# A change to a kernel

A Trainium2 kernel in Tile for eight cores. Each change is traced through the code before it is run; then its result is given, and at the end why.

## The inputs

From the reference program:

~~~python
kernel_name = 'mk_adj_resnorm_d4_adj_r2_aa1e63'
~~~

The reference program's inputs, by name, type and shape, before any split over the cores:

~~~text
x: bfloat16 [2048, 256]
adj: bfloat16 [2048, 2048]
L0_gnn_W: bfloat16 [8, 256, 32]
L0_gnn_b: bfloat16 [8, 32]
L1_gnn_W: bfloat16 [256, 1024]
L1_gnn_a: bfloat16 [4, 512, 1]
L2_gnn_W1: bfloat16 [512, 256]
L2_gnn_b1: bfloat16 [256]
L2_gnn_W2: bfloat16 [512, 256]
L2_gnn_b2: bfloat16 [256]
L3_gnn_W: bfloat16 [256, 256]
~~~

## The kernel

This version passes the check below.

~~~python
import concourse.bass as bass
from concourse import mybir
from concourse.masks import make_identity
BF = mybir.dt.bfloat16
F32 = mybir.dt.float32
ACTF = mybir.ActivationFunctionType
ALU = mybir.AluOpType
AX = mybir.AxisListType
def input_shard_spec():
    return {"adj": (("core_a", "core_b", "hbm"), None)}
def kernel(tc, ins, outs):
    nc = tc.nc
    out = outs[0]
    groups = [list(range(8))]
    x, adj = ins["x"], ins["adj"]
    W0, b0 = ins["L0_gnn_W"], ins["L0_gnn_b"]
    W1, a1 = ins["L1_gnn_W"], ins["L1_gnn_a"]
    W2a, b2a, W2b, b2b = ins["L2_gnn_W1"], ins["L2_gnn_b1"], ins["L2_gnn_W2"], ins["L2_gnn_b2"]
    W3 = ins["L3_gnn_W"]
    with tc.sbuf_pool(name="sb", bufs=1) as sb, tc.sbuf_pool(name="wk", bufs=2) as wk, \
            tc.psum_pool(name="ps", bufs=1) as ps:
        def bank_a(shape, dt=F32):
            return ps.tile(shape, dt, name="pa", tag="a", bufs=4)
        def bank_t(shape, dt=BF):
            return ps.tile(shape, dt, name="pt", tag="t", bufs=2)
        def bank_y():
            return ps.tile([128, 256], F32, name="py", tag="y", bufs=2)
        adj_sb = sb.tile([128, 2, 2048], BF, name="adj_sb")
        x_all = sb.tile([128, 8, 2, 256], BF, name="x_all")
        x_own = sb.tile([128, 2, 256], BF, name="x_own")
        adjv = adj[:, :].rearrange("(p b) j -> p b j", b=2)
        xv = x[:, :].rearrange("(r p f) d -> p r f d", r=8, p=128)
        for g in range(4):
            nc.sync.dma_start(out=adj_sb[:, :, g * 512:(g + 1) * 512], in_=adjv[:, :, g * 512:(g + 1) * 512])
            nc.scalar.dma_start(out=x_all[:, 2 * g:2 * g + 2], in_=xv[:, 2 * g:2 * g + 2])
        W0_sb = sb.tile([128, 2, 8, 32], BF, name="W0_sb")
        for kc in range(2):
            nc.sync.dma_start(out=W0_sb[:, kc], in_=W0[:, kc * 128:(kc + 1) * 128, :].rearrange("h k e -> k h e"))
        pid = nc.sync.partition_id()
        nc.sync.dma_start(out=x_own[:], in_=x[bass.ds(pid * 256, 256), :].rearrange("(p f) d -> p f d", f=2))
        W1_sb = sb.tile([128, 2, 1024], BF, name="W1_sb")
        nc.scalar.dma_start(out=W1_sb[:], in_=W1[:, :].rearrange("(c k) n -> k c n", k=128))
        a16 = sb.tile([16, 128], BF, name="a16")
        nc.sync.dma_start(out=a16[:], in_=a1[:, :, :].flatten().rearrange("(q d) -> q d", d=128))
        bias = sb.tile([1, 3, 256], BF, name="bias")
        for n, bsrc in enumerate((b0[:, :].flatten(), b2a[:], b2b[:])):
            nc.sync.dma_start(out=bias[:, n], in_=bsrc.unsqueeze(0))
        W2a_sb = sb.tile([128, 4, 256], BF, name="W2a_sb")
        W2b_sb = sb.tile([128, 4, 256], BF, name="W2b_sb")
        W3_sb = sb.tile([128, 2, 256], BF, name="W3_sb")
        nc.scalar.dma_start(out=W2a_sb[:], in_=W2a[:, :].rearrange("(c k) n -> k c n", k=128))
        nc.scalar.dma_start(out=W2b_sb[:], in_=W2b[:, :].rearrange("(c k) n -> k c n", k=128))
        nc.scalar.dma_start(out=W3_sb[:], in_=W3[:, :].rearrange("(c k) n -> k c n", k=128))
        ident = sb.tile([128, 128], BF, name="ident")
        make_identity(nc, ident[:])
        identp = sb.tile([128, 2, 256], BF, name="identp")
        nc.vector.memset(identp[:], 0.0)
        for b in range(2):
            nc.vector.tensor_copy(identp[:, b, b * 128:(b + 1) * 128], ident[:])
        ident4 = sb.tile([4, 4], F32, name="ident4")
        nc.vector.tensor_copy(ident4[:], ident[0:4, 0:4])
        ones = sb.tile([128, 128], BF, name="ones")
        nc.vector.memset(ones[:], 1.0)
        eps = sb.tile([128, 1], F32, name="eps")
        nc.vector.memset(eps[:], 1e-5)
        e1_own = sb.tile([128, 2, 258], BF, name="e1_own")
        nc.vector.memset(e1_own[:, :, 256:258], 4.0)
        e2_own = sb.tile([128, 2, 256], BF, name="e2_own")
        e3_own = sb.tile([128, 2, 256], BF, name="e3_own")
        e4_own = sb.tile([128, 2, 256], BF, name="e4_own")
        o_own = sb.tile([128, 2, 256], BF, name="o_own")
        d_own = sb.tile([4, 2, 128], F32, name="d_own")
        E1 = [sb.tile([128, 8, 258], BF, name=f"E1_{b}") for b in range(2)]
        E2 = [sb.tile([128, 8, 256], BF, name=f"E2_{b}") for b in range(2)]
        E3 = [sb.tile([128, 8, 256], BF, name=f"E3_{b}") for b in range(2)]
        E4 = [sb.tile([128, 8, 256], BF, name=f"E4_{b}") for b in range(2)]
        EO = [sb.tile([128, 8, 256], BF, name=f"EO_{b}") for b in range(2)]
        D = sb.tile([4, 8, 256], F32, name="D")
        adjT = sb.tile([128, 16, 2, 128], BF, name="adjT")
        def exchange(pairs):
            with tc.collective(replica_groups=groups, shared_outs=[o[:] for o, _ in pairs], sems=len(pairs)) as cc:
                for sem, (o, i) in zip(cc.sems, pairs):
                    inc = cc.remote_dma_broadcast_einops(o[:], i, remote_sem=sem, repeat="R p f -> S p R f")
                    cc.wait_inc(sem, inc, acquire=[o[:]])
        def aggregate(src, extra=None):
            res = wk.tile([128, 2, 256], BF, name="aggT")
            accs = [bank_a([128, 256]) for _ in range(2)]
            if extra is not None:
                for b in range(2):
                    for dc in range(2):
                        nc.tensor.matmul(accs[dc][:], lhsT=extra[:, b, dc * 128:(dc + 1) * 128], rhs=identp[:, b],
                                         start=(b == 0), stop=False)
            order = [(b, r) for b in range(2) for r in range(8)]
            for n, (b, r) in enumerate(order):
                for dc in range(2):
                    nc.tensor.matmul(accs[dc][:], lhsT=src(r, b)[:, dc * 128:(dc + 1) * 128],
                                     rhs=adjT[:, 2 * r + b].rearrange("p a i -> p (a i)"),
                                     start=(n == 0 and extra is None), stop=(n == 15))
            for dc in range(2):
                if dc == 0:
                    nc.scalar.copy(res[:, dc], accs[dc][:])
                else:
                    nc.vector.tensor_copy(res[:, dc], accs[dc][:])
            return res
        def ln_stats(src, extra_scale=None):
            st = wk.tile([128, 6], F32, name="st", bufs=4)
            mv = wk.tile([128, 2], F32, name="mv", bufs=4)
            lv = wk.tile([128, 1], F32, name="lv", bufs=4)
            rs = wk.tile([128, 1], F32, name="rs", bufs=4)
            nc.vector.bn_stats(st[:], src)
            nc.vector.bn_aggr(mv[:], st[:])
            nc.scalar.activation(lv[:], mv[:, 1:2], ACTF.Ln, bias=eps[:])
            nc.scalar.activation(rs[:], lv[:], ACTF.Exp, scale=-0.5)
            return mv, rs
        def ln_apply(dst, src, mv, rs):
            nc.vector.tensor_scalar(dst, src, mv[:, 0:1], rs[:], ALU.subtract, ALU.mult)
        def transposed(src, name):
            dst = sb.tile([128, 2, 256], BF, name=name)
            pt = bank_t([128, 2, 256])
            for b in range(2):
                for dc in range(2):
                    nc.tensor.transpose(pt[:, dc, b * 128:(b + 1) * 128], src[:, b, dc * 128:(dc + 1) * 128], ident[:])
            nc.vector.tensor_copy(dst[:], pt[:])
            return dst
        for g in range(4):
            pt = bank_t([128, 4, 2, 128])
            for c in range(4):
                cc_ = 4 * g + c
                r, f = cc_ // 2, cc_ % 2
                for b in range(2):
                    nc.tensor.transpose(pt[:, c, b], adj_sb[:, b, r * 256 + f:r * 256 + 256:2], ident[:])
            if g % 2 == 0:
                nc.vector.tensor_copy(adjT[:, 4 * g:4 * g + 4], pt[:])
            else:
                nc.scalar.copy(adjT[:, 4 * g:4 * g + 4], pt[:])
        aggT = aggregate(lambda r, b: x_all[:, r, b])
        for b in range(2):
            y = bank_y()
            nc.tensor.matmul(y[:], lhsT=ident[:], rhs=x_own[:, b], start=True, stop=False)
            nc.tensor.matmul(y[:], lhsT=ones[0:1, :], rhs=bias[:, 0], start=False, stop=False)
            for dc in range(2):
                nc.tensor.matmul(y[:], lhsT=aggT[:, dc, b * 128:(b + 1) * 128],
                                 rhs=W0_sb[:, dc].rearrange("p h e -> p (h e)"), start=False, stop=(dc == 1))
            mv, rs = ln_stats(y[:])
            ln_apply(e1_own[:, b, 0:256], y[:], mv, rs)
        pt = bank_t([128, 16])
        nc.tensor.transpose(pt[:], a16[:], ident[0:16, 0:16])
        aT = sb.tile([128, 16], BF, name="aT")
        nc.vector.tensor_copy(aT[:], pt[:])
        W1T = sb.tile([128, 2, 8, 128], BF, name="W1T")
        for kc in range(2):
            pt = bank_t([128, 8, 128])
            for q in range(8):
                nc.tensor.transpose(pt[:, q], W1_sb[:, kc, q * 128:(q + 1) * 128], ident[:])
            nc.vector.tensor_copy(W1T[:, kc], pt[:])
        pw = bank_a([128, 2, 4, 2])
        for kc in range(2):
            for h in range(4):
                for dc in range(2):
                    nc.tensor.matmul(pw[:, kc, h], lhsT=W1T[:, kc, 2 * h + dc],
                                     rhs=aT[:, 4 * h + dc:4 * h + 4:2], start=(dc == 0), stop=(dc == 1))
        WaD = sb.tile([128, 2, 4], BF, name="WaD")
        WaS = sb.tile([128, 2, 4, 128], BF, name="WaS")
        nc.vector.tensor_copy(WaD[:], pw[:, :, :, 1])
        nc.vector.tensor_copy(WaS[:].rearrange("p c h m -> p (c h) m"),
                              pw[:, :, :, 0].rearrange("p c h -> p (c h)").unsqueeze(2).to_broadcast([128, 8, 128]))
        x1T = transposed(e1_own, "x1T")
        pd = bank_a([4, 256])
        for dc in range(2):
            nc.tensor.matmul(pd[:], lhsT=WaD[:, dc], rhs=x1T[:, dc], start=(dc == 0), stop=(dc == 1))
        nc.vector.tensor_copy(d_own[:].rearrange("h b i -> h (b i)"), pd[:])
        exchange([(E1[0], e1_own[:, 0]), (E1[1], e1_own[:, 1]),
                  (D, d_own[:].rearrange("h b i -> h (b i)"))])
        r_bc = sb.tile([128, 4, 256], BF, name="r_bc")
        for hp in range(2):
            pss = bank_a([128, 2, 256])
            for hh in range(2):
                for dc in range(2):
                    nc.tensor.matmul(pss[:, hh], lhsT=WaS[:, dc, 2 * hp + hh], rhs=x1T[:, dc],
                                     start=(dc == 0), stop=(dc == 1))
            nc.scalar.activation(r_bc[:, 2 * hp:2 * hp + 2], pss[:], ACTF.Exp, scale=0.99)
        eaT = sb.tile([128, 16, 256], BF, name="eaT")
        for g in range(4):
            nc.scalar.activation(eaT[:, 4 * g:4 * g + 4], adjT[:, 4 * g:4 * g + 4].rearrange("p c a i -> p c (a i)"), ACTF.Exp)
        dg = bank_a([128, 2])
        for b in range(2):
            for c in range(16):
                nc.tensor.matmul(dg[:, b:b + 1], lhsT=adjT[:, c, b], rhs=ones[:, 0:1], start=(c == 0), stop=(c == 15))
        dinv = sb.tile([128, 2], F32, name="dinv")
        one1 = sb.tile([128, 1], F32, name="one1")
        nc.vector.memset(one1[:], 1.0)
        nc.scalar.activation(dinv[:], dg[:], ACTF.Ln, bias=one1[:])
        nc.scalar.activation(dinv[:], dinv[:], ACTF.Exp, scale=-0.5)
        pdt = bank_t([128, 16, 4], F32)
        for c in range(16):
            r, b = c // 2, c % 2
            nc.tensor.transpose(pdt[:, c], D[:, r, b * 128:(b + 1) * 128], ident4[:])
        v = sb.tile([128, 16, 4], F32, name="v")
        vp = sb.tile([128, 16, 4], F32, name="vp")
        nc.scalar.activation(v[:], pdt[:], ACTF.Exp)
        nc.scalar.activation(vp[:], pdt[:], ACTF.Exp, scale=0.01)
        y1 = [bank_y() for _ in range(2)]
        for b in range(2):
            nc.tensor.matmul(y1[b][:], lhsT=ident[:], rhs=e1_own[:, b, 0:256], start=True, stop=False)
        corder = [2 * r + f for f in range(2) for r in range(8)]
        for h in range(4):
            po = [bank_a([128, 257]) for _ in range(2)]
            P = wk.tile([128, 16, 256], BF, name="P")
            for g in range(4):
                for n in range(4 * g, 4 * g + 4):
                    c = corder[n]
                    nc.vector.tensor_scalar(P[:, n], r_bc[:, h], v[:, c, h:h + 1], vp[:, c, h:h + 1], ALU.mult, ALU.max)
                f = g // 2
                r0 = (4 * g) % 8
                eav = eaT[:].rearrange("p (r f) i -> p f r i", f=2)[:, f, r0:r0 + 4]
                nc.vector.tensor_tensor(P[:, 4 * g:4 * g + 4], P[:, 4 * g:4 * g + 4], eav, ALU.mult)
                for n in range(4 * g, 4 * g + 4):
                    c = corder[n]
                    for b in range(2):
                        nc.tensor.matmul(po[b][:], lhsT=P[:, n, b * 128:(b + 1) * 128],
                                         rhs=E1[c % 2][:, c // 2, 0:257], start=(n == 0), stop=(n == 15))
            att = wk.tile([128, 2, 256], BF, name="att")
            attT = wk.tile([128, 2, 256], BF, name="attT")
            pt = bank_t([128, 2, 256])
            for b in range(2):
                rz = wk.tile([128, 1], F32, name="rz", bufs=4)
                nc.vector.reciprocal(rz[:], po[b][:, 256:257])
                nc.scalar.activation(att[:, b], po[b][:, 0:256], ACTF.Copy, scale=rz[:])
                for dc in range(2):
                    nc.tensor.transpose(pt[:, dc, b * 128:(b + 1) * 128], att[:, b, dc * 128:(dc + 1) * 128], ident[:])
            nc.scalar.copy(attT[:], pt[:])
            for b in range(2):
                for dc in range(2):
                    nc.tensor.matmul(y1[b][:], lhsT=attT[:, dc, b * 128:(b + 1) * 128],
                                     rhs=W1_sb[:, dc, h * 256:(h + 1) * 256],
                                     start=False, stop=(h == 3 and dc == 1))
        x2f = sb.tile([128, 2, 256], F32, name="x2f")
        for b in range(2):
            mv, rs = ln_stats(y1[b][:])
            ln_apply(e2_own[:, b], y1[b][:], mv, rs)
            nc.vector.tensor_copy(x2f[:, b], e2_own[:, b])
        exchange([(E2[0], e2_own[:, 0]), (E2[1], e2_own[:, 1])])
        x2T = transposed(e2_own, "x2T")
        aggT = aggregate(lambda r, b: E2[b][:, r])
        xh = sb.tile([128, 2, 256], F32, name="xh")
        for b in range(2):
            y = bank_y()
            nc.tensor.matmul(y[:], lhsT=ones[0:1, :], rhs=bias[:, 1], start=True, stop=False)
            for dc in range(2):
                nc.tensor.matmul(y[:], lhsT=x2T[:, dc, b * 128:(b + 1) * 128], rhs=W2a_sb[:, dc], start=False, stop=False)
            for dc in range(2):
                nc.tensor.matmul(y[:], lhsT=aggT[:, dc, b * 128:(b + 1) * 128], rhs=W2a_sb[:, 2 + dc], start=False, stop=(dc == 1))
            nc.scalar.activation(e3_own[:, b], y[:], ACTF.Relu)
            nc.vector.tensor_tensor(xh[:, b], e3_own[:, b], x2f[:, b], ALU.add)
        exchange([(E3[0], e3_own[:, 0]), (E3[1], e3_own[:, 1])])
        hT = transposed(e3_own, "hT")
        aggT = aggregate(lambda r, b: E3[b][:, r])
        x3f = sb.tile([128, 2, 256], F32, name="x3f")
        for b in range(2):
            y = bank_y()
            nc.tensor.matmul(y[:], lhsT=ones[0:1, :], rhs=bias[:, 2], start=True, stop=False)
            for dc in range(2):
                nc.tensor.matmul(y[:], lhsT=hT[:, dc, b * 128:(b + 1) * 128], rhs=W2b_sb[:, dc], start=False, stop=False)
            for dc in range(2):
                nc.tensor.matmul(y[:], lhsT=aggT[:, dc, b * 128:(b + 1) * 128], rhs=W2b_sb[:, 2 + dc], start=False, stop=(dc == 1))
            y3 = wk.tile([128, 256], F32, name="y3")
            nc.vector.scalar_tensor_tensor(y3[:], y[:], 0.0, xh[:, b], ALU.max, ALU.add)
            mv, rs = ln_stats(y3[:])
            rd = wk.tile([128, 1], F32, name="rd")
            nc.vector.tensor_tensor(rd[:], rs[:], dinv[:, b:b + 1], ALU.mult)
            ln_apply(e4_own[:, b], y3[:], mv, rd)
            ln_apply(x3f[:, b], y3[:], mv, rs)
        exchange([(E4[0], e4_own[:, 0]), (E4[1], e4_own[:, 1])])
        aggT = aggregate(lambda r, b: E4[b][:, r], extra=e4_own)
        for b in range(2):
            y = bank_y()
            for dc in range(2):
                nc.tensor.matmul(y[:], lhsT=aggT[:, dc, b * 128:(b + 1) * 128], rhs=W3_sb[:, dc], start=(dc == 0), stop=(dc == 1))
            z = wk.tile([128, 256], F32, name="z")
            nc.scalar.activation(z[:], y[:], ACTF.Relu, scale=dinv[:, b:b + 1])
            y4 = wk.tile([128, 256], F32, name="y4")
            nc.vector.tensor_tensor(y4[:], z[:], x3f[:, b], ALU.add)
            mv, rs = ln_stats(y4[:])
            ln_apply(o_own[:, b], y4[:], mv, rs)
        exchange([(EO[0], o_own[:, 0]), (EO[1], o_own[:, 1])])
        ov = out[:, :].rearrange("(r p f) d -> p r f d", r=8, p=128)
        for b in range(2):
            (nc.sync if b == 0 else nc.scalar).dma_start(out=ov[:, :, b], in_=EO[b][:])
~~~

## The check

Each version is built for the chip and then run in the instruction-level simulator with its race detector on. The run must end, and the outputs must be finite and agree with the reference within bounds. A version can fail by a data race, a semaphore race, a deadlock, NaN or inf, wrong values, a read of memory that it has not written, or a refusal by the build. The simulator fills memory that was never written with NaN and refuses most reads of bytes that still belong to an earlier tile. Tile gives a tile its slot at its first write; tiles of one tag take their slots in the order in which the code first writes them, while other ready work may be reordered; a deadlock over slots is found when the kernel is built.

## Change 1, to the kernel above

~~~diff
--- before.py
+++ after.py
@@ -5,7 +5,8 @@
 F32 = mybir.dt.float32
 ACTF = mybir.ActivationFunctionType
 ALU = mybir.AluOpType
-AX = mybir.AxisListType
+ENG = mybir.EngineType
+XW = 262
 def input_shard_spec():
     return {"adj": (("core_a", "core_b", "hbm"), None)}
 def kernel(tc, ins, outs):
@@ -18,91 +19,86 @@
     W2a, b2a, W2b, b2b = ins["L2_gnn_W1"], ins["L2_gnn_b1"], ins["L2_gnn_W2"], ins["L2_gnn_b2"]
     W3 = ins["L3_gnn_W"]
     with tc.sbuf_pool(name="sb", bufs=1) as sb, tc.sbuf_pool(name="wk", bufs=2) as wk, \
-            tc.psum_pool(name="ps", bufs=1) as ps:
+            tc.psum_pool(name="ps", bufs=1) as ps, \
+            tc.manual_schedule(engines={ENG.PE, ENG.DVE, ENG.Activation}):
         def bank_a(shape, dt=F32):
             return ps.tile(shape, dt, name="pa", tag="a", bufs=4)
         def bank_t(shape, dt=BF):
             return ps.tile(shape, dt, name="pt", tag="t", bufs=2)
         def bank_y():
             return ps.tile([128, 256], F32, name="py", tag="y", bufs=2)
+        a16 = sb.tile([16, 128], BF, name="a16")
+        W1_sb = sb.tile([128, 2, 1024], BF, name="W1_sb")
         adj_sb = sb.tile([128, 2, 2048], BF, name="adj_sb")
         x_all = sb.tile([128, 8, 2, 256], BF, name="x_all")
         x_own = sb.tile([128, 2, 256], BF, name="x_own")
+        W0_sb = sb.tile([128, 2, 8, 32], BF, name="W0_sb")
+        bias = sb.tile([1, 3, 256], BF, name="bias")
+        W2a_sb = sb.tile([128, 4, 256], BF, name="W2a_sb")
+        W2b_sb = sb.tile([128, 4, 256], BF, name="W2b_sb")
+        W3_sb = sb.tile([128, 2, 256], BF, name="W3_sb")
         adjv = adj[:, :].rearrange("(p b) j -> p b j", b=2)
         xv = x[:, :].rearrange("(r p f) d -> p r f d", r=8, p=128)
+        nc.sync.dma_start(out=a16[:], in_=a1[:, :, :].flatten().rearrange("(q d) -> q d", d=128))
+        for kc in range(2):
+            nc.sync.dma_start(out=W1_sb[:, kc], in_=W1[kc * 128:(kc + 1) * 128, :])
         for g in range(4):
             nc.sync.dma_start(out=adj_sb[:, :, g * 512:(g + 1) * 512], in_=adjv[:, :, g * 512:(g + 1) * 512])
-            nc.scalar.dma_start(out=x_all[:, 2 * g:2 * g + 2], in_=xv[:, 2 * g:2 * g + 2])
-        W0_sb = sb.tile([128, 2, 8, 32], BF, name="W0_sb")
+            nc.sync.dma_start(out=x_all[:, 2 * g:2 * g + 2], in_=xv[:, 2 * g:2 * g + 2])
         for kc in range(2):
             nc.sync.dma_start(out=W0_sb[:, kc], in_=W0[:, kc * 128:(kc + 1) * 128, :].rearrange("h k e -> k h e"))
         pid = nc.sync.partition_id()
         nc.sync.dma_start(out=x_own[:], in_=x[bass.ds(pid * 256, 256), :].rearrange("(p f) d -> p f d", f=2))
-        W1_sb = sb.tile([128, 2, 1024], BF, name="W1_sb")
-        nc.scalar.dma_start(out=W1_sb[:], in_=W1[:, :].rearrange("(c k) n -> k c n", k=128))
-        a16 = sb.tile([16, 128], BF, name="a16")
-        nc.sync.dma_start(out=a16[:], in_=a1[:, :, :].flatten().rearrange("(q d) -> q d", d=128))
-        bias = sb.tile([1, 3, 256], BF, name="bias")
         for n, bsrc in enumerate((b0[:, :].flatten(), b2a[:], b2b[:])):
             nc.sync.dma_start(out=bias[:, n], in_=bsrc.unsqueeze(0))
-        W2a_sb = sb.tile([128, 4, 256], BF, name="W2a_sb")
-        W2b_sb = sb.tile([128, 4, 256], BF, name="W2b_sb")
-        W3_sb = sb.tile([128, 2, 256], BF, name="W3_sb")
-        nc.scalar.dma_start(out=W2a_sb[:], in_=W2a[:, :].rearrange("(c k) n -> k c n", k=128))
-        nc.scalar.dma_start(out=W2b_sb[:], in_=W2b[:, :].rearrange("(c k) n -> k c n", k=128))
-        nc.scalar.dma_start(out=W3_sb[:], in_=W3[:, :].rearrange("(c k) n -> k c n", k=128))
+        nc.scalar.preload_act_table_set("natural_log_exp_and_others")
         ident = sb.tile([128, 128], BF, name="ident")
         make_identity(nc, ident[:])
-        identp = sb.tile([128, 2, 256], BF, name="identp")
-        nc.vector.memset(identp[:], 0.0)
-        for b in range(2):
-            nc.vector.tensor_copy(identp[:, b, b * 128:(b + 1) * 128], ident[:])
-        ident4 = sb.tile([4, 4], F32, name="ident4")
-        nc.vector.tensor_copy(ident4[:], ident[0:4, 0:4])
         ones = sb.tile([128, 128], BF, name="ones")
         nc.vector.memset(ones[:], 1.0)
         eps = sb.tile([128, 1], F32, name="eps")
         nc.vector.memset(eps[:], 1e-5)
-        e1_own = sb.tile([128, 2, 258], BF, name="e1_own")
-        nc.vector.memset(e1_own[:, :, 256:258], 4.0)
+        one1 = sb.tile([128, 1], F32, name="one1")
+        nc.vector.memset(one1[:], 1.0)
+        identp = sb.tile([128, 2, 256], BF, name="identp")
+        nc.gpsimd.memset(identp[:], 0.0)
+        for b in range(2):
+            nc.gpsimd.tensor_copy(identp[:, b, b * 128:(b + 1) * 128], ident[:])
+        X = sb.tile([128, 4, 2, XW], BF, name="X")
+        nc.gpsimd.memset(X[:, :, :, 257:258], 0.0)
+        x1 = sb.tile([128, 2, 256], BF, name="x1")
         e2_own = sb.tile([128, 2, 256], BF, name="e2_own")
         e3_own = sb.tile([128, 2, 256], BF, name="e3_own")
         e4_own = sb.tile([128, 2, 256], BF, name="e4_own")
         o_own = sb.tile([128, 2, 256], BF, name="o_own")
-        d_own = sb.tile([4, 2, 128], F32, name="d_own")
-        E1 = [sb.tile([128, 8, 258], BF, name=f"E1_{b}") for b in range(2)]
+        EH = [[sb.tile([128, 8, XW], BF, name=f"EH{h}_{b}") for b in range(2)] for h in range(4)]
         E2 = [sb.tile([128, 8, 256], BF, name=f"E2_{b}") for b in range(2)]
         E3 = [sb.tile([128, 8, 256], BF, name=f"E3_{b}") for b in range(2)]
         E4 = [sb.tile([128, 8, 256], BF, name=f"E4_{b}") for b in range(2)]
         EO = [sb.tile([128, 8, 256], BF, name=f"EO_{b}") for b in range(2)]
-        D = sb.tile([4, 8, 256], F32, name="D")
         adjT = sb.tile([128, 16, 2, 128], BF, name="adjT")
+        eaT = sb.tile([128, 2, 8, 256], BF, name="eaT")
+        def warm(n, width=256):
+            pt = bank_t([128, 512], F32)
+            for _ in range(n):
+                nc.tensor.matmul(pt[:, 0:width], lhsT=ident[:], rhs=identp[:].rearrange("p b i -> p (b i)")[:, 0:width],
+                                 start=True, stop=True)
         def exchange(pairs):
             with tc.collective(replica_groups=groups, shared_outs=[o[:] for o, _ in pairs], sems=len(pairs)) as cc:
                 for sem, (o, i) in zip(cc.sems, pairs):
                     inc = cc.remote_dma_broadcast_einops(o[:], i, remote_sem=sem, repeat="R p f -> S p R f")
                     cc.wait_inc(sem, inc, acquire=[o[:]])
-        def aggregate(src, extra=None):
+        def agg_mm(accs, src, n, c, extra):
+            for dc in range(2):
+                nc.tensor.matmul(accs[dc][:], lhsT=src[:, dc * 128:(dc + 1) * 128],
+                                 rhs=adjT[:, c].rearrange("p a i -> p (a i)"),
+                                 start=(n == 0 and not extra), stop=(n == 15))
+        def evac_agg(accs):
             res = wk.tile([128, 2, 256], BF, name="aggT")
-            accs = [bank_a([128, 256]) for _ in range(2)]
-            if extra is not None:
-                for b in range(2):
-                    for dc in range(2):
-                        nc.tensor.matmul(accs[dc][:], lhsT=extra[:, b, dc * 128:(dc + 1) * 128], rhs=identp[:, b],
-                                         start=(b == 0), stop=False)
-            order = [(b, r) for b in range(2) for r in range(8)]
-            for n, (b, r) in enumerate(order):
-                for dc in range(2):
-                    nc.tensor.matmul(accs[dc][:], lhsT=src(r, b)[:, dc * 128:(dc + 1) * 128],
-                                     rhs=adjT[:, 2 * r + b].rearrange("p a i -> p (a i)"),
-                                     start=(n == 0 and extra is None), stop=(n == 15))
-            for dc in range(2):
-                if dc == 0:
-                    nc.scalar.copy(res[:, dc], accs[dc][:])
-                else:
-                    nc.vector.tensor_copy(res[:, dc], accs[dc][:])
+            nc.scalar.copy(res[:, 0], accs[0][:])
+            nc.vector.tensor_copy(res[:, 1], accs[1][:])
             return res
-        def ln_stats(src, extra_scale=None):
+        def ln_stats(src):
             st = wk.tile([128, 6], F32, name="st", bufs=4)
             mv = wk.tile([128, 2], F32, name="mv", bufs=4)
             lv = wk.tile([128, 1], F32, name="lv", bufs=4)
@@ -114,35 +110,11 @@
             return mv, rs
         def ln_apply(dst, src, mv, rs):
             nc.vector.tensor_scalar(dst, src, mv[:, 0:1], rs[:], ALU.subtract, ALU.mult)
-        def transposed(src, name):
-            dst = sb.tile([128, 2, 256], BF, name=name)
-            pt = bank_t([128, 2, 256])
-            for b in range(2):
-                for dc in range(2):
-                    nc.tensor.transpose(pt[:, dc, b * 128:(b + 1) * 128], src[:, b, dc * 128:(dc + 1) * 128], ident[:])
-            nc.vector.tensor_copy(dst[:], pt[:])
-            return dst
-        for g in range(4):
-            pt = bank_t([128, 4, 2, 128])
-            for c in range(4):
-                cc_ = 4 * g + c
-                r, f = cc_ // 2, cc_ % 2
-                for b in range(2):
-                    nc.tensor.transpose(pt[:, c, b], adj_sb[:, b, r * 256 + f:r * 256 + 256:2], ident[:])
-            if g % 2 == 0:
-                nc.vector.tensor_copy(adjT[:, 4 * g:4 * g + 4], pt[:])
-            else:
-                nc.scalar.copy(adjT[:, 4 * g:4 * g + 4], pt[:])
-        aggT = aggregate(lambda r, b: x_all[:, r, b])
-        for b in range(2):
-            y = bank_y()
-            nc.tensor.matmul(y[:], lhsT=ident[:], rhs=x_own[:, b], start=True, stop=False)
-            nc.tensor.matmul(y[:], lhsT=ones[0:1, :], rhs=bias[:, 0], start=False, stop=False)
-            for dc in range(2):
-                nc.tensor.matmul(y[:], lhsT=aggT[:, dc, b * 128:(b + 1) * 128],
-                                 rhs=W0_sb[:, dc].rearrange("p h e -> p (h e)"), start=False, stop=(dc == 1))
-            mv, rs = ln_stats(y[:])
-            ln_apply(e1_own[:, b, 0:256], y[:], mv, rs)
+        def transpose_own(dst, src, b):
+            pt = bank_t([128, 2, 128])
+            for dc in range(2):
+                nc.tensor.transpose(pt[:, dc], src[:, b, dc * 128:(dc + 1) * 128], ident[:])
+            nc.vector.tensor_copy(dst[:, :, b * 128:(b + 1) * 128], pt[:])
         pt = bank_t([128, 16])
         nc.tensor.transpose(pt[:], a16[:], ident[0:16, 0:16])
         aT = sb.tile([128, 16], BF, name="aT")
@@ -159,130 +131,209 @@
                 for dc in range(2):
                     nc.tensor.matmul(pw[:, kc, h], lhsT=W1T[:, kc, 2 * h + dc],
                                      rhs=aT[:, 4 * h + dc:4 * h + 4:2], start=(dc == 0), stop=(dc == 1))
-        WaD = sb.tile([128, 2, 4], BF, name="WaD")
-        WaS = sb.tile([128, 2, 4, 128], BF, name="WaS")
-        nc.vector.tensor_copy(WaD[:], pw[:, :, :, 1])
-        nc.vector.tensor_copy(WaS[:].rearrange("p c h m -> p (c h) m"),
-                              pw[:, :, :, 0].rearrange("p c h -> p (c h)").unsqueeze(2).to_broadcast([128, 8, 128]))
-        x1T = transposed(e1_own, "x1T")
-        pd = bank_a([4, 256])
-        for dc in range(2):
-            nc.tensor.matmul(pd[:], lhsT=WaD[:, dc], rhs=x1T[:, dc], start=(dc == 0), stop=(dc == 1))
-        nc.vector.tensor_copy(d_own[:].rearrange("h b i -> h (b i)"), pd[:])
-        exchange([(E1[0], e1_own[:, 0]), (E1[1], e1_own[:, 1]),
-                  (D, d_own[:].rearrange("h b i -> h (b i)"))])
-        r_bc = sb.tile([128, 4, 256], BF, name="r_bc")
-        for hp in range(2):
-            pss = bank_a([128, 2, 256])
-            for hh in range(2):
-                for dc in range(2):
-                    nc.tensor.matmul(pss[:, hh], lhsT=WaS[:, dc, 2 * hp + hh], rhs=x1T[:, dc],
-                                     start=(dc == 0), stop=(dc == 1))
-            nc.scalar.activation(r_bc[:, 2 * hp:2 * hp + 2], pss[:], ACTF.Exp, scale=0.99)
-        eaT = sb.tile([128, 16, 256], BF, name="eaT")
+        Wa = sb.tile([128, 2, 2, 4], BF, name="Wa")
+        nc.vector.tensor_copy(Wa[:], pw[:].rearrange("p c h s -> p c s h"))
+        accs = [bank_a([128, 256]) for _ in range(2)]
+        def adj_tr(g):
+            pt = bank_t([128, 4, 2, 128])
+            for c in range(4):
+                r, f = (4 * g + c) // 2, c % 2
+                for b in range(2):
+                    nc.tensor.transpose(pt[:, c, b], adj_sb[:, b, r * 256 + f:r * 256 + 256:2], ident[:])
+            nc.vector.tensor_copy(adjT[:, 4 * g:4 * g + 4], pt[:])
+        def ea_exp(g):
+            nc.scalar.activation(eaT[:, :, 2 * g:2 * g + 2],
+                                 adjT[:, 4 * g:4 * g + 4].rearrange("p (r f) a i -> p f r (a i)", f=2), ACTF.Exp)
         for g in range(4):
-            nc.scalar.activation(eaT[:, 4 * g:4 * g + 4], adjT[:, 4 * g:4 * g + 4].rearrange("p c a i -> p c (a i)"), ACTF.Exp)
-        dg = bank_a([128, 2])
+            adj_tr(g)
+            if g < 2:
+                ea_exp(g)
+            for c in range(4 * g, 4 * g + 4):
+                agg_mm(accs, x_all[:, c // 2, c % 2], c, c, False)
+        aggT = evac_agg(accs)
+        x1T = sb.tile([128, 2, 256], BF, name="x1T")
+        ys = []
+        for b in range(2):
+            y = bank_y()
+            ys.append(y)
+            nc.tensor.matmul(y[:], lhsT=ident[:], rhs=x_own[:, b], start=True, stop=False)
+            nc.tensor.matmul(y[:], lhsT=ones[0:1, :], rhs=bias[:, 0], start=False, stop=False)
+            for dc in range(2):
+                nc.tensor.matmul(y[:], lhsT=aggT[:, dc, b * 128:(b + 1) * 128],
+                                 rhs=W0_sb[:, dc].rearrange("p h e -> p (h e)"), start=False, stop=(dc == 1))
+        st = [ln_stats(ys[b][:]) for b in range(2)]
+        rb = sb.tile([128, 2, 4], BF, name="rb")
+        vp = sb.tile([128, 2, 4], F32, name="vp")
+        sdr = sb.tile([128, 2, 8], F32, name="sdr")
+        def head_rows(h, b, psd=None):
+            ph = bank_a([128, 256])
+            for dc in range(2):
+                nc.tensor.matmul(ph[:], lhsT=x1T[:, dc, b * 128:(b + 1) * 128],
+                                 rhs=W1_sb[:, dc, h * 256:(h + 1) * 256], start=(dc == 0), stop=(dc == 1))
+            return ph
+        for b in range(2):
+            ln_apply(x1[:, b], ys[b][:], *st[b])
+            transpose_own(x1T, x1, b)
+            psd = bank_t([128, 8], F32)
+            for dc in range(2):
+                nc.tensor.matmul(psd[:], lhsT=x1T[:, dc, b * 128:(b + 1) * 128],
+                                 rhs=Wa[:, dc].rearrange("p s h -> p (s h)"), start=(dc == 0), stop=(dc == 1))
+            ph = head_rows(0, b)
+            nc.vector.tensor_copy(sdr[:, b], psd[:])
+            nc.scalar.activation(vp[:, b], sdr[:, b, 4:8], ACTF.Exp, scale=0.01)
+            if b == 0:
+                nc.scalar.activation(X[:, 0, b, 0:256], ph[:], ACTF.Copy, scale=vp[:, b, 0:1])
+            else:
+                nc.vector.tensor_scalar(X[:, 0, b, 0:256], ph[:], vp[:, b, 0:1], None, ALU.mult)
+            nc.scalar.activation(X[:, :, b, 258:260].bitcast(F32), sdr[:, b, 4:8].unsqueeze(2), ACTF.Exp, scale=0.99)
+            nc.vector.tensor_scalar(X[:, :, b, 256:257], vp[:, b].unsqueeze(2), 4.0, None, ALU.mult)
+            nc.vector.tensor_copy(X[:, :, b, 260:262].bitcast(F32), sdr[:, b, 4:8].unsqueeze(2))
+            nc.scalar.activation(rb[:, b], sdr[:, b, 0:4], ACTF.Exp, scale=0.99)
+        with tc.collective(replica_groups=groups, shared_outs=[EH[h][b][:] for h in range(4) for b in range(2)],
+                           sems=8) as cc:
+            def send(h, b):
+                sem = cc.sems[2 * h + b]
+                inc = cc.remote_dma_broadcast_einops(EH[h][b][:], X[:, h, b], remote_sem=sem, repeat="R p f -> S p R f")
+                cc.wait_inc(sem, inc, acquire=[EH[h][b][:]])
+            send(0, 0)
+            send(0, 1)
+            r_bc = sb.tile([128, 4, 256], BF, name="r_bc")
+            for hp in range(2):
+                pr = bank_a([128, 2, 256])
+                for hh in range(2):
+                    for b in range(2):
+                        nc.tensor.matmul(pr[:, hh, b * 128:(b + 1) * 128],
+                                         lhsT=rb[:, b, 2 * hp + hh:2 * hp + hh + 1].to_broadcast([128, 128]),
+                                         rhs=ident[:], start=True, stop=True)
+                nc.vector.tensor_copy(r_bc[:, 2 * hp:2 * hp + 2], pr[:])
+            for h in range(1, 4):
+                for b in range(2):
+                    ph = head_rows(h, b)
+                    nc.scalar.activation(X[:, h, b, 0:256], ph[:], ACTF.Copy, scale=vp[:, b, h:h + 1])
+                    send(h, b)
+                if h < 3:
+                    ea_exp(h + 1)
+        nc.scalar.dma_start(out=W2a_sb[:], in_=W2a[:, :].rearrange("(c k) n -> k c n", k=128))
+        nc.scalar.dma_start(out=W2b_sb[:], in_=W2b[:, :].rearrange("(c k) n -> k c n", k=128))
+        nc.scalar.dma_start(out=W3_sb[:], in_=W3[:, :].rearrange("(c k) n -> k c n", k=128))
+        dg = bank_t([128, 2], F32)
         for b in range(2):
             for c in range(16):
                 nc.tensor.matmul(dg[:, b:b + 1], lhsT=adjT[:, c, b], rhs=ones[:, 0:1], start=(c == 0), stop=(c == 15))
         dinv = sb.tile([128, 2], F32, name="dinv")
-        one1 = sb.tile([128, 1], F32, name="one1")
-        nc.vector.memset(one1[:], 1.0)
         nc.scalar.activation(dinv[:], dg[:], ACTF.Ln, bias=one1[:])
         nc.scalar.activation(dinv[:], dinv[:], ACTF.Exp, scale=-0.5)
-        pdt = bank_t([128, 16, 4], F32)
-        for c in range(16):
-            r, b = c // 2, c % 2
-            nc.tensor.transpose(pdt[:, c], D[:, r, b * 128:(b + 1) * 128], ident4[:])
-        v = sb.tile([128, 16, 4], F32, name="v")
-        vp = sb.tile([128, 16, 4], F32, name="vp")
-        nc.scalar.activation(v[:], pdt[:], ACTF.Exp)
-        nc.scalar.activation(vp[:], pdt[:], ACTF.Exp, scale=0.01)
         y1 = [bank_y() for _ in range(2)]
         for b in range(2):
-            nc.tensor.matmul(y1[b][:], lhsT=ident[:], rhs=e1_own[:, b, 0:256], start=True, stop=False)
-        corder = [2 * r + f for f in range(2) for r in range(8)]
+            nc.tensor.matmul(y1[b][:], lhsT=ident[:], rhs=x1[:, b], start=True, stop=False)
+        pend = None
+        def finish(pend):
+            h, att = pend
+            for b in range(2):
+                nc.tensor.matmul(y1[b][:], lhsT=ident[:], rhs=att[:, b], start=False, stop=(h == 3))
         for h in range(4):
             po = [bank_a([128, 257]) for _ in range(2)]
-            P = wk.tile([128, 16, 256], BF, name="P")
             for g in range(4):
-                for n in range(4 * g, 4 * g + 4):
-                    c = corder[n]
-                    nc.vector.tensor_scalar(P[:, n], r_bc[:, h], v[:, c, h:h + 1], vp[:, c, h:h + 1], ALU.mult, ALU.max)
-                f = g // 2
-                r0 = (4 * g) % 8
-                eav = eaT[:].rearrange("p (r f) i -> p f r i", f=2)[:, f, r0:r0 + 4]
-                nc.vector.tensor_tensor(P[:, 4 * g:4 * g + 4], P[:, 4 * g:4 * g + 4], eav, ALU.mult)
-                for n in range(4 * g, 4 * g + 4):
-                    c = corder[n]
+                f, r0 = g // 2, (4 * g) % 8
+                P = wk.tile([128, 4, 256], BF, name="P", bufs=8)
+                for k in range(4):
+                    nc.vector.tensor_scalar(P[:, k], r_bc[:, h], EH[h][f][:, r0 + k, 258:260].bitcast(F32), 1.0,
+                                            ALU.mult, ALU.max)
+                eng = nc.gpsimd if g % 2 == 0 else nc.vector
+                eng.tensor_tensor(P[:], P[:], eaT[:, f, r0:r0 + 4], ALU.mult)
+                for k in range(4):
+                    n = 4 * g + k
                     for b in range(2):
-                        nc.tensor.matmul(po[b][:], lhsT=P[:, n, b * 128:(b + 1) * 128],
-                                         rhs=E1[c % 2][:, c // 2, 0:257], start=(n == 0), stop=(n == 15))
+                        nc.tensor.matmul(po[b][:], lhsT=P[:, k, b * 128:(b + 1) * 128],
+                                         rhs=EH[h][f][:, r0 + k, 0:257], start=(n == 0), stop=(n == 15))
+                if g == 0 and pend is not None:
+                    finish(pend)
             att = wk.tile([128, 2, 256], BF, name="att")
-            attT = wk.tile([128, 2, 256], BF, name="attT")
-            pt = bank_t([128, 2, 256])
             for b in range(2):
                 rz = wk.tile([128, 1], F32, name="rz", bufs=4)
                 nc.vector.reciprocal(rz[:], po[b][:, 256:257])
                 nc.scalar.activation(att[:, b], po[b][:, 0:256], ACTF.Copy, scale=rz[:])
-                for dc in range(2):
-                    nc.tensor.transpose(pt[:, dc, b * 128:(b + 1) * 128], att[:, b, dc * 128:(dc + 1) * 128], ident[:])
-            nc.scalar.copy(attT[:], pt[:])
-            for b in range(2):
-                for dc in range(2):
-                    nc.tensor.matmul(y1[b][:], lhsT=attT[:, dc, b * 128:(b + 1) * 128],
-                                     rhs=W1_sb[:, dc, h * 256:(h + 1) * 256],
-                                     start=False, stop=(h == 3 and dc == 1))
+            pend = (h, att)
+        finish(pend)
         x2f = sb.tile([128, 2, 256], F32, name="x2f")
-        for b in range(2):
-            mv, rs = ln_stats(y1[b][:])
-            ln_apply(e2_own[:, b], y1[b][:], mv, rs)
+        st = [ln_stats(y1[b][:]) for b in range(2)]
+        for b in range(2):
+            ln_apply(e2_own[:, b], y1[b][:], *st[b])
+        exchange([(E2[0], e2_own[:, 0]), (E2[1], e2_own[:, 1])])
+        for b in range(2):
             nc.vector.tensor_copy(x2f[:, b], e2_own[:, b])
-        exchange([(E2[0], e2_own[:, 0]), (E2[1], e2_own[:, 1])])
-        x2T = transposed(e2_own, "x2T")
-        aggT = aggregate(lambda r, b: E2[b][:, r])
+        order = [(f, r) for f in range(2) for r in range(8)]
+        x2T = sb.tile([128, 2, 256], BF, name="x2T")
+        for b in range(2):
+            transpose_own(x2T, e2_own, b)
+        warm(20)
+        accs = [bank_a([128, 256]) for _ in range(2)]
+        ys = [bank_y() for _ in range(2)]
+        for b in range(2):
+            nc.tensor.matmul(ys[b][:], lhsT=ones[0:1, :], rhs=bias[:, 1], start=True, stop=False)
+            for dc in range(2):
+                nc.tensor.matmul(ys[b][:], lhsT=x2T[:, dc, b * 128:(b + 1) * 128], rhs=W2a_sb[:, dc], start=False, stop=False)
+        for n, (f, r) in enumerate(order):
+            agg_mm(accs, E2[f][:, r], n, 2 * r + f, False)
+        aggT = evac_agg(accs)
         xh = sb.tile([128, 2, 256], F32, name="xh")
         for b in range(2):
-            y = bank_y()
-            nc.tensor.matmul(y[:], lhsT=ones[0:1, :], rhs=bias[:, 1], start=True, stop=False)
-            for dc in range(2):
-                nc.tensor.matmul(y[:], lhsT=x2T[:, dc, b * 128:(b + 1) * 128], rhs=W2a_sb[:, dc], start=False, stop=False)
-            for dc in range(2):
-                nc.tensor.matmul(y[:], lhsT=aggT[:, dc, b * 128:(b + 1) * 128], rhs=W2a_sb[:, 2 + dc], start=False, stop=(dc == 1))
-            nc.scalar.activation(e3_own[:, b], y[:], ACTF.Relu)
+            for dc in range(2):
+                nc.tensor.matmul(ys[b][:], lhsT=aggT[:, dc, b * 128:(b + 1) * 128], rhs=W2a_sb[:, 2 + dc], start=False, stop=(dc == 1))
+        nc.scalar.activation(e3_own[:, 0], ys[0][:], ACTF.Relu)
+        nc.vector.tensor_scalar(e3_own[:, 1], ys[1][:], 0.0, None, ALU.max)
+        exchange([(E3[0], e3_own[:, 0]), (E3[1], e3_own[:, 1])])
+        hT = sb.tile([128, 2, 256], BF, name="hT")
+        for b in range(2):
+            transpose_own(hT, e3_own, b)
             nc.vector.tensor_tensor(xh[:, b], e3_own[:, b], x2f[:, b], ALU.add)
-        exchange([(E3[0], e3_own[:, 0]), (E3[1], e3_own[:, 1])])
-        hT = transposed(e3_own, "hT")
-        aggT = aggregate(lambda r, b: E3[b][:, r])
+        warm(20)
+        accs = [bank_a([128, 256]) for _ in range(2)]
+        ys = [bank_y() for _ in range(2)]
+        for b in range(2):
+            nc.tensor.matmul(ys[b][:], lhsT=ones[0:1, :], rhs=bias[:, 2], start=True, stop=False)
+            for dc in range(2):
+                nc.tensor.matmul(ys[b][:], lhsT=hT[:, dc, b * 128:(b + 1) * 128], rhs=W2b_sb[:, dc], start=False, stop=False)
+        for n, (f, r) in enumerate(order):
+            agg_mm(accs, E3[f][:, r], n, 2 * r + f, False)
+        aggT = evac_agg(accs)
         x3f = sb.tile([128, 2, 256], F32, name="x3f")
-        for b in range(2):
-            y = bank_y()
-            nc.tensor.matmul(y[:], lhsT=ones[0:1, :], rhs=bias[:, 2], start=True, stop=False)
-            for dc in range(2):
-                nc.tensor.matmul(y[:], lhsT=hT[:, dc, b * 128:(b + 1) * 128], rhs=W2b_sb[:, dc], start=False, stop=False)
-            for dc in range(2):
-                nc.tensor.matmul(y[:], lhsT=aggT[:, dc, b * 128:(b + 1) * 128], rhs=W2b_sb[:, 2 + dc], start=False, stop=(dc == 1))
-            y3 = wk.tile([128, 256], F32, name="y3")
-            nc.vector.scalar_tensor_tensor(y3[:], y[:], 0.0, xh[:, b], ALU.max, ALU.add)
-            mv, rs = ln_stats(y3[:])
+        y3 = [wk.tile([128, 256], F32, name="y3") for _ in range(2)]
+        st = []
+        for b in range(2):
+            for dc in range(2):
+                nc.tensor.matmul(ys[b][:], lhsT=aggT[:, dc, b * 128:(b + 1) * 128], rhs=W2b_sb[:, 2 + dc], start=False, stop=(dc == 1))
+            nc.vector.scalar_tensor_tensor(y3[b][:], ys[b][:], 0.0, xh[:, b], ALU.max, ALU.add)
+            st.append(ln_stats(y3[b][:]))
+        for b in range(2):
             rd = wk.tile([128, 1], F32, name="rd")
-            nc.vector.tensor_tensor(rd[:], rs[:], dinv[:, b:b + 1], ALU.mult)
-            ln_apply(e4_own[:, b], y3[:], mv, rd)
-            ln_apply(x3f[:, b], y3[:], mv, rs)
+            nc.vector.tensor_tensor(rd[:], st[b][1][:], dinv[:, b:b + 1], ALU.mult)
+            ln_apply(e4_own[:, b], y3[b][:], st[b][0], rd)
         exchange([(E4[0], e4_own[:, 0]), (E4[1], e4_own[:, 1])])
-        aggT = aggregate(lambda r, b: E4[b][:, r], extra=e4_own)
+        for b in range(2):
+            ln_apply(x3f[:, b], y3[b][:], *st[b])
+        accs = [bank_a([128, 256]) for _ in range(2)]
+        for b in range(2):
+            for dc in range(2):
+                nc.tensor.matmul(accs[dc][:], lhsT=e4_own[:, b, dc * 128:(dc + 1) * 128], rhs=identp[:, b],
+                                 start=(b == 0), stop=False)
+        warm(20)
+        for n, (f, r) in enumerate(order):
+            agg_mm(accs, E4[f][:, r], n, 2 * r + f, True)
+        aggT = evac_agg(accs)
+        st, y4 = [], []
         for b in range(2):
             y = bank_y()
             for dc in range(2):
                 nc.tensor.matmul(y[:], lhsT=aggT[:, dc, b * 128:(b + 1) * 128], rhs=W3_sb[:, dc], start=(dc == 0), stop=(dc == 1))
             z = wk.tile([128, 256], F32, name="z")
             nc.scalar.activation(z[:], y[:], ACTF.Relu, scale=dinv[:, b:b + 1])
-            y4 = wk.tile([128, 256], F32, name="y4")
-            nc.vector.tensor_tensor(y4[:], z[:], x3f[:, b], ALU.add)
-            mv, rs = ln_stats(y4[:])
-            ln_apply(o_own[:, b], y4[:], mv, rs)
+            y4.append(wk.tile([128, 256], F32, name="y4"))
+            nc.vector.tensor_tensor(y4[b][:], z[:], x3f[:, b], ALU.add)
+            st.append(ln_stats(y4[b][:]))
+        for b in range(2):
+            ln_apply(o_own[:, b], y4[b][:], *st[b])
         exchange([(EO[0], o_own[:, 0]), (EO[1], o_own[:, 1])])
         ov = out[:, :].rearrange("(r p f) d -> p r f d", r=8, p=128)
         for b in range(2):
-            (nc.sync if b == 0 else nc.scalar).dma_start(out=ov[:, :, b], in_=EO[b][:])
+            nc.sync.dma_start(out=ov[:, :, b], in_=EO[b][:])
~~~

### Trace

1. Hunks in order.
- Header: `AX` goes; `ENG` and `XW = 262` appear.
- `tc.manual_schedule(engines={ENG.PE, ENG.DVE, ENG.Activation})` wraps the body.
- Loads: all early loads move to `nc.sync`, W1 in two halves; W2a, W2b and W3 are loaded on `nc.scalar` after the first collective.
- Setup: `preload_act_table_set`; `identp` moves to GpSimd; `X` [128,4,2,262], `x1` and eight `EH` tiles replace `e1_own`, `E1`, `d_own`, `D`, `ident4`.
- Helpers: `warm`, `agg_mm`, `evac_agg`, `transpose_own`; `eaT` becomes [128,2,8,256].
- Stage 1: `Wa`, `rb`, `vp`, `sdr`, `head_rows`, and one collective with 8 semaphores and compute inside it.
- Attention: `P` [128,4,256] with 8 buffers, half the multiplies on GpSimd, `att` added through `ident`.
- Stages 2 to 4: reordered, with `warm(20)`; the final stores both go on sync.

2. Attention algebra. Before, P was max(e^{0.99s}·e^d, e^{0.01d})·ea and multiplied E1 = [x1, 4]. Now P is max(r·e^{0.99d}, 1)·ea, and the row is `vp`·(x1·W1_h) with column 256 equal to 4·`vp`, where `vp` = e^{0.01d}. Factoring e^{0.01d_j} out of the max gives the same numerator and denominator. Applying W1 before the sum over j instead of after it is linear. The head sum in `y1` is kept by `finish`, with `start=False` after `rhs=x1[:, b]` with `start=True`. The algebra closes.

3. Are s and d swapped? `pw[..., 1]` used to feed D and `pw[..., 0]` fed r. `Wa` is `p c s h`, flattened to `(s h)`, so `psd` columns 0:4 are s and 4:8 are d. `rb` reads `sdr[:, b, 0:4]`; `vp` and column 258 read `4:8`. They are not swapped.

4. `X` bytes. A row is 262 bf16, or 524 bytes. Columns 0:256 come from ACT or DVE, 256 from DVE, 257 from the GpSimd memset, 258:260 from ACT as fp32, and 260:262 from a DVE copy. Every byte that a send reads is therefore written. Is the fp32 view aligned? For b=0 the offset is 516 bytes, for b=1 it is 524+516=1040, and the h stride is 1048; all are multiples of 4. In `EH` the row stride is 524, and r=7 gives 3668+516=4184, also a multiple of 4. The Trainium skill's rule on operand start alignment is met. Shapes agree: [128,4,1] on both sides of the three small writes.

5. `eaT` coverage. `ea_exp(g)` writes r in 2g..2g+1 for both f from chunks 4g..4g+3 = 2r+f. Calls: g=0 and 1 in the transpose loop, then `ea_exp(h + 1)` for h=1 and 2 gives 2 and 3. All 8 r are written. Head 0, g=1 reads f=0, r 4..7, which come from `ea_exp(2)` and `ea_exp(3)`; both precede it in the code.

6. `r_bc`. The stationary operand is `rb[:, b, h:h+1]` broadcast, so out[m,i] = Σ_k rb[k]·ident[k,i] = rb[i] on every partition. This is the needed row layout. The step of 0 is inside the column-step range that the Trainium skill gives for fast weight load. Four single matmuls with `start=True` share one 2 KiB bank, but a first flag clears bits and not data, and none of the four accumulates across the others. It closes.

7. PSUM slots with PE, DVE and ACT in code order. The tags take 4+2+2 = 8 banks.
- Tag a: `pw` a0, `accs` a1 and a2, `ph` b=0 in a3, `ph` b=1 in a0 (the `Wa` copy is earlier on DVE), `pr` in a1 and a2 (evacuated earlier), then six `ph`, each freed by an ACT read that waits only for PE and `vp`. `po` pairs alternate; head 2 reuses head 0's pair, freed by head 0's reciprocal and ACT copy, which stand before head 1's end on both engines.
- Tag t, in the loop that writes `x1`: `pt`, `psd`, `pt`, `psd`; each is copied by DVE before its slot is wanted again. `warm`'s tile has no reader and frees after its writes on PE.
- Tag y: `ys` pair, then `y1` after both `ln_apply`; later pairs follow in the same way, and the last stage takes two.
No slot waits for a reader placed after its own requester.

8. The head loop as a possible cycle. DVE order for head h is P0..P3, then `reciprocal`. The latter needs PE to finish head h, whose matmuls need P0..P3 and GpSimd's multiplies. In head h+1, PE runs g=0, then `finish` of h, needing ACT's `att`, which needs DVE's `rz`; DVE issued that before P of h+1. `P` has 8 slots, two heads, so P0 of head 2 waits for PE on P0 of head 0. `att` has 2 slots; head 2's waits for `finish` of head 0 inside head 1. No cycle exists.

9. GpSimd legality. Its work includes `memset`, SBUF copies and `tensor_tensor(P, P, eaT)`, with no PSUM operand. It multiplies in place after DVE's four writes and before PE's reads; these are dependencies on one tile, ordered by Tile.

10. The wide collective. Can a send depend on a receive? `send(h, b)` for h≥1 needs `head_rows` on PE (x1T and W1) and the ACT scaling; `r_bc` needs `rb`. None reads `EH`. Even if each wait followed its send on one queue, all cores run the same order, so each arrival comes from a send that precedes the matching wait. Semaphore indices 2h+b run 0..7, one per buffer, and `EH` is never reused. `X[:, h]` is written before its send and never again. Whether compute is allowed inside the collective block is not shown by the printed lines.

11. Other operands. `preload_act_table_set` names a set that the Trainium skill lists with exp and ln, with cheap functions such as relu and copy in every set. `tensor_scalar(..., None, ALU.mult)` is a one-op form. Each `scalar_tensor_tensor` has one PSUM tensor. `warm` reads `ident` and `identp`, both written.

12. Late stages. `st` lists hold two `mv`/`rs` pairs out of 4 slots; `y3`, `y4`, `z` and `rd` have 2 slots and at most two live. `accs` in the E4 stage open with `start=(b == 0)` and `agg_mm` gets `extra` True, so it never restarts; `warm` writes another bank in between. `order` with `2 * r + f` matches the old aggregation. W2a, W2b and W3 are loaded before their first reads.

13. SBUF. The largest parts are `EH` 33,536 bytes, E2..EO 32,768, `P` 16,384, and adj/x/adjT/eaT 32,768. The whole is near 165 KiB per partition, well below 208.

14. Forecast. No race, cycle or unwritten read was found. Rounding of `vp`-scaled rows and `att` to bf16 is of the size the earlier version already carried. The riskiest new access is the fp32 scalar read inside `EH` at 258:260, closed by `X[:, :, b, 258:260].bitcast(F32)` standing before `send(0, 0)` and by the 524-byte row. The remaining doubt is how the builder takes compute in the collective under a manual schedule. The expectation is a pass.

Verdict before the run: it passes the check (chance of passing: 82 in 100).

### Result

The version produced NaN or inf.

~~~text
concourse.bass_interp.WorkerFailure: Worker process crashed during simulation: 1 (exit code 1), 4 (exit code 1)
Worker 1 raised bass_rust.NonfiniteError: X_150 has 3 nan elements, 0.0089456106870229%
(The other workers' errors are in this exception's `raised`, and on stderr.)
~~~

## Trying a fix

The message says that `X_150` has 3 NaN elements, 0.00894561 percent. That makes 33536 elements, 128 * 262: one `X[:, h, b]` row block, the source of a send. An unwritten column would hold 128 NaNs, not 3. The change stores fp32 words at 258:260 and 260:262 through `bitcast(F32)`, but the send reads them as BF. The upper half of a finite word is finite; the lower half is arbitrary mantissa bits, of which 254 of 65536 patterns are bf16 NaNs. The 256 such words of a block give about one NaN, so 3 is likely chance. The repair tried here makes both halves finite. A zero in 258 below a bf16 value in 259 is exactly that value read as fp32, leaving readers and sends unchanged. Nothing reads 260:262, so that second instance goes.

~~~diff
--- before.py
+++ after.py
@@ -7,5 +7,5 @@
 ALU = mybir.AluOpType
 ENG = mybir.EngineType
-XW = 262
+XW = 260
 def input_shard_spec():
     return {"adj": (("core_a", "core_b", "hbm"), None)}
@@ -66,5 +66,5 @@
             nc.gpsimd.tensor_copy(identp[:, b, b * 128:(b + 1) * 128], ident[:])
         X = sb.tile([128, 4, 2, XW], BF, name="X")
-        nc.gpsimd.memset(X[:, :, :, 257:258], 0.0)
+        nc.gpsimd.memset(X[:, :, :, 257:259], 0.0)
         x1 = sb.tile([128, 2, 256], BF, name="x1")
         e2_own = sb.tile([128, 2, 256], BF, name="e2_own")
@@ -186,7 +186,6 @@
             else:
                 nc.vector.tensor_scalar(X[:, 0, b, 0:256], ph[:], vp[:, b, 0:1], None, ALU.mult)
-            nc.scalar.activation(X[:, :, b, 258:260].bitcast(F32), sdr[:, b, 4:8].unsqueeze(2), ACTF.Exp, scale=0.99)
+            nc.scalar.activation(X[:, :, b, 259:260], sdr[:, b, 4:8].unsqueeze(2), ACTF.Exp, scale=0.99)
             nc.vector.tensor_scalar(X[:, :, b, 256:257], vp[:, b].unsqueeze(2), 4.0, None, ALU.mult)
-            nc.vector.tensor_copy(X[:, :, b, 260:262].bitcast(F32), sdr[:, b, 4:8].unsqueeze(2))
             nc.scalar.activation(rb[:, b], sdr[:, b, 0:4], ACTF.Exp, scale=0.99)
         with tc.collective(replica_groups=groups, shared_outs=[EH[h][b][:] for h in range(4) for b in range(2)],
~~~

Every sent column is now a finite bf16 value: 0:257 as before, zeros in 257:259 and the exponential in 259. The 520-byte row keeps the fp32 reads at byte 516 on multiples of 4. The new cost is rounding e^{0.99d} to bf16, the same size as the rounding of `r_bc` and `P`, so the bounds should hold. What remains is a second fault in the later stages, which the stopped run may have hidden. Chance of passing: 77 in 100.

The patched version passed the check.

The pass confirms that the NaN patterns were the fault and that the bounds allow e^{0.99d} in bf16; the patched version was not run on a chip. The patch only quiets the check: on a chip the packed fp32 bytes would have arrived unchanged, so there was no fault there to cure. It does so by changing the values sent, and gives up fp32 precision in that scalar and the copy of d. "Nothing reads 260:262" is too wide: `send` read those columns, though no computation did. No run tested dropping that copy alone.

## Why change 1 failed

The simulator judges a read by the dtype of its access pattern: the element count in the message is that of a bf16 slice, so fp32 bytes sent as BF are tested as bf16 values. Before the change, d travelled from `d_own` to `D`, both F32 tiles. On a chip the broadcast is a same-dtype copy of bytes that are later read as F32, so only the checker objects.

The trace in hindsight. Step 4 went wrong. It established that "Every byte that a send reads is therefore written" and that the fp32 views were aligned, and closed there. It never asked in which dtype `cc.remote_dma_broadcast_einops(EH[h][b][:], X[:, h, b], ...)` reads those bytes, although `X` is declared BF.

Step 14 picked one of the two packed words as riskiest but looked at the receiving F32 read, which is sound, instead of the send. Step 10's doubt about compute inside the collective is answered by the patched version, which keeps that structure; `cc.wait_inc` also holds no engine by default. Step 13's total recounts to about 161 KiB plus small tiles, not 165; its conclusion stands. The trace named no second fault.

To carry over. When a change packs fp32 words into a bf16 buffer, check the dtype of every read of the packed bytes, DMA sends included: the low half of a finite fp32 word can be a bf16 NaN to the simulator.
